# Splitting the input-drive and output-projection matmuls of the tensor engine into two column ranges spread over more steps of the recurrence

A Trainium2 kernel in raw Bass, reviewed for correctness before it was run.

## The reference

~~~python
import numpy as np
import jax
import jax.numpy as jnp
def _softmax(x, axis=-1):
    return jax.nn.softmax(x, axis=axis)
def _gelu(x):
    return jax.nn.gelu(x, approximate=True)
def _silu(x):
    return jax.nn.silu(x)
def _sigmoid(x):
    return jax.nn.sigmoid(x)
def _layernorm(x, axis=-1, eps=1e-05):
    m = jnp.mean(x, axis=axis, keepdims=True)
    v = jnp.var(x, axis=axis, keepdims=True)
    return (x - m) / jnp.sqrt(v + eps)
def _scatter_add(tgt, idx, src, axis=0):
    return tgt.at[idx].add(src)
def _segment_sum(src, seg, n):
    return jax.ops.segment_sum(src, seg, n)
kernel_name = 'mk_cond_resid_d2_seqx_r4_eb8187'
def setup_inputs(seed: int=0):
    np.random.seed(seed)
    _w = jnp.asarray
    def _rec_inputs():
        import jax
        import jax.numpy as jnp
        _rk = jax.random.key(seed)
        x = -0.0003929 + 0.9999 * jax.random.normal(jax.random.fold_in(_rk, 1), (16, 256, 256), jnp.float32)
        _lenS = 256 - jax.random.randint(jax.random.fold_in(_rk, 7), (16,), 0, max(1, 256 // 4) + 1, jnp.int32)
        _lenS2 = 256 - jax.random.randint(jax.random.fold_in(_rk, 8), (16,), 0, max(1, 256 // 4) + 1, jnp.int32)
        cond_1024 = 0.00061147 + 0.102565 * jax.random.normal(jax.random.fold_in(_rk, 11), (16, 256), jnp.float32)
        return (x, cond_1024)
    x, cond_1024 = _rec_inputs()
    def _L0_cond_setup():
        import jax, jax.numpy as jnp
        import numpy as np
        key = jax.random.key(seed)
        ks = jax.random.split(key, 8)
        B, L, D, N, K = (4, 1024, 256, 64, 4)
        return {'x': jax.random.normal(ks[0], (B, L, D), dtype=jnp.float32), 'conv_w': jax.random.normal(ks[1], (K, 1, D), dtype=jnp.float32) * 0.1, 'conv_b': jnp.zeros((D,), dtype=jnp.float32), 'Wp': jax.random.normal(ks[2], (D, 2 * N), dtype=jnp.float32) * (1.0 / np.sqrt(D)), 'bp': jnp.zeros((2 * N,), dtype=jnp.float32), 'Ws': jax.random.normal(ks[3], (D, N), dtype=jnp.float32) * (1.0 / np.sqrt(D)), 'bs': jnp.zeros((N,), dtype=jnp.float32), 'A_log': jax.random.normal(ks[4], (N,), dtype=jnp.float32) * 0.02, 'dt_log': jax.random.normal(ks[5], (N,), dtype=jnp.float32) * 0.02, 'Wo': jax.random.normal(ks[6], (N, D), dtype=jnp.float32) * (1.0 / np.sqrt(N)), 'bo': jnp.zeros((D,), dtype=jnp.float32)}
    _L0_cond_all = _L0_cond_setup()
    _L0_cond_in = {k: v for k, v in _L0_cond_all.items() if k in ('conv_b', 'Wp', 'bp', 'Ws', 'bs', 'A_log', 'dt_log', 'Wo', 'bo')}
    del _L0_cond_all
    def _L1_cond_setup():
        import jax, jax.numpy as jnp
        import numpy as np
        import math
        N, T, D, H = (128, 128, 256, 256)
        key = jax.random.key(seed)
        k1, k2, k3, k4 = jax.random.split(key, 4)
        x = jax.random.normal(k1, (N, T, D), dtype=jnp.float32)
        h0 = jax.random.normal(k2, (N, H), dtype=jnp.float32)
        Wx = jax.random.normal(k3, (D, H), dtype=jnp.float32) / math.sqrt(D)
        Wh = jax.random.normal(k4, (H, H), dtype=jnp.float32) / math.sqrt(H)
        b = jnp.zeros((H,), dtype=jnp.float32)
        return {'x': x, 'h0': h0, 'Wx': Wx, 'Wh': Wh, 'b': b}
    _L1_cond_all = _L1_cond_setup()
    _L1_cond_in = {k: v for k, v in _L1_cond_all.items() if k in ('Wx', 'Wh', 'b')}
    del _L1_cond_all
    return {'x': x, 'cond_1024': cond_1024, 'L0_cond_conv_b': _L0_cond_in['conv_b'], 'L0_cond_Wp': _L0_cond_in['Wp'], 'L0_cond_bp': _L0_cond_in['bp'], 'L0_cond_Ws': _L0_cond_in['Ws'], 'L0_cond_bs': _L0_cond_in['bs'], 'L0_cond_A_log': _L0_cond_in['A_log'], 'L0_cond_dt_log': _L0_cond_in['dt_log'], 'L0_cond_Wo': _L0_cond_in['Wo'], 'L0_cond_bo': _L0_cond_in['bo'], 'L1_cond_Wx': _L1_cond_in['Wx'], 'L1_cond_Wh': _L1_cond_in['Wh'], 'L1_cond_b': _L1_cond_in['b']}
def reference(x, cond_1024, L0_cond_conv_b, L0_cond_Wp, L0_cond_bp, L0_cond_Ws, L0_cond_bs, L0_cond_A_log, L0_cond_dt_log, L0_cond_Wo, L0_cond_bo, L1_cond_Wx, L1_cond_Wh, L1_cond_b):
    import jax
    import jax.numpy as jnp
    def _L0_cond_ref(x, conv_w, conv_b, Wp, bp, Ws, bs, A_log, dt_log, Wo, bo):
        import jax, jax.numpy as jnp
        import numpy as np
        B, L, D = x.shape
        K = conv_w.shape[0]
        N = Ws.shape[1]
        x_pad = jnp.pad(x, ((0, 0), (K - 1, 0), (0, 0)))
        conv = conv_b + sum((x_pad[:, k:k + L, :] * conv_w[k, 0] for k in range(K)))
        proj = conv @ Wp + bp
        B_t = jax.nn.softplus(proj[..., :N])
        C_t = jnp.tanh(proj[..., N:])
        u = x @ Ws + bs
        A = -jax.nn.softplus(A_log)
        dt = jax.nn.softplus(dt_log)
        decay = 1.0 + dt * A
        def step(state, inputs):
            u_t, b_t, c_t = inputs
            state = decay * state + dt * b_t * u_t
            return (state, c_t * state)
        init = jnp.zeros((B, N), dtype=x.dtype)
        xs = tuple((jnp.swapaxes(a, 0, 1) for a in (u, B_t, C_t)))
        _, ys = jax.lax.scan(step, init, xs, unroll=4)
        y = jnp.swapaxes(ys, 0, 1)
        return y @ Wo + bo
    def _L1_cond_ref(x, h0, Wx, Wh, b):
        import jax, jax.numpy as jnp
        import numpy as np
        import math
        N, T, D, H = (128, 128, 256, 256)
        xW = jnp.einsum('ntd,dh->nth', x, Wx) + b
        def step(h_prev, xw_t):
            h_next = jnp.tanh(h_prev @ Wh + xw_t)
            return (h_next, h_next)
        _, hs = jax.lax.scan(step, h0, jnp.swapaxes(xW, 0, 1))
        return jnp.swapaxes(hs, 0, 1)
    x = x + _L0_cond_ref(x, cond_1024[:, None, :], L0_cond_conv_b, L0_cond_Wp, L0_cond_bp, L0_cond_Ws, L0_cond_bs, L0_cond_A_log, L0_cond_dt_log, L0_cond_Wo, L0_cond_bo)
    x = x + _L1_cond_ref(x, cond_1024, L1_cond_Wx, L1_cond_Wh, L1_cond_b)
    return x
_drawn_inputs = setup_inputs
def setup_inputs(seed=0):
    import zlib
    import numpy as np
    out = dict(_drawn_inputs(seed))
    spreads = {'L0_cond_conv_b': (0.0, 0.1),
     'L0_cond_bp': (0.0, 0.1),
     'L0_cond_bs': (0.0, 0.1),
     'L0_cond_bo': (0.0, 0.1),
     'L1_cond_b': (0.0, 0.1)}
    factors = {'L0_cond_A_log': 22.436, 'L0_cond_dt_log': 8.0}
    for name, (base, spread) in spreads.items():
        noise = np.random.default_rng([zlib.crc32(name.encode()), seed]).standard_normal(out[name].shape)
        drawn = base * np.exp(spread * noise) if base else spread * noise
        out[name] = jnp.asarray(drawn.astype(out[name].dtype))
    for name, factor in factors.items():
        out[name] = (out[name] * factor).astype(out[name].dtype)
    return out
~~~

## The kernel before

This version passed the check below.

Parts that the change does not touch are left out, as marked.

~~~python
import concourse.bass as bass
from concourse import mybir
from contextlib import ExitStack
FP32 = mybir.dt.float32
BF16 = mybir.dt.bfloat16
ACT = mybir.ActivationFunctionType
ALU = mybir.AluOpType
SQUARE_SCALE = 0.5188665390014648
LOG1P = [(-0.042396362870931625, 0.8761447668075562), (-0.7386612892150879, 0.7267640233039856),
         (-1.2038626670837402, 0.11630015820264816), (0.5237411260604858, 0.29748833179473877)]
class Chunk:
    def __init__(self, lap, at):
        self.lap, self.at = lap, at
    def __add__(self, d):
        return Chunk(self.lap, self.at + d)
    def count(self, per_chunk, plus):
        v = per_chunk * self.at + plus
        return v if isinstance(self.lap, int) else self.lap * (4 * per_chunk) + v
    def laps(self, per_lap, plus=0):
        v = per_lap * (self.at // 4 + 1 + plus)
        return v if isinstance(self.lap, int) else self.lap * per_lap + v
    @property
    def slot(self):
        return self.at % 4
    @property
    def pair(self):
        return self.at % 2
def build(nc, x, cond, conv_b, Wp, bp, Ws, bs, A_log, dt_log, Wo, bo, Wx, Wh, b, out):
    B, L, D = x.shape
    N = Ws.shape[1]
    TAPS = B
    P = 128
    HALVES = D // P
    STEPS = 16
    COLS = STEPS * B
    CHUNKS = L // STEPS
    RING = 4
    HALO = (TAPS - 1) * B
    TILE_T = P // B
    TILES = COLS // P
    BH = B // 2
    POOL_TAPS = 8
    PE_TAPS = {1: (6, 4), 2: (3, 3)}
    FIRST_POOL_TAPS = {1: (4, 4), 2: (5, 5)}
    FIRST_LOOPED, LAPS = 1, 3
    assert CHUNKS == FIRST_LOOPED + RING * LAPS + 3 and 2 * N == P and TILES == 2 and HALVES == 2
    ctx = ExitStack()
    with ctx:
        def sb(name, shape, dt=FP32):
            return ctx.enter_context(nc.sbuf_tensor(name, shape, dt))
        def pb(name, shape):
            return ctx.enter_context(nc.psum_tensor(name, shape, FP32))
        def sem(name):
            return ctx.enter_context(nc.semaphore(name))
        MOST = max(max(taps) for taps in PE_TAPS.values())
        Wp_sb = sb("Wp_sb", [P, HALVES, 2 * N])
        Ws_sb = sb("Ws_sb", [P, HALVES, N])
        Wx_sb = sb("Wx_sb", [P, HALVES, D])
        Wh_sb = sb("Wh_sb", [P, HALVES, D])
        Wh_rest = sb("Wh_rest", [P, HALVES, D])
        Wh_parts = sb("Wh_parts", [P, 3, HALVES, D], BF16)
        diagonals = sb("diagonals", [P, HALVES, MOST, P])
        Wo_bo = sb("Wo_bo", [N + 1, D])
        Wo_boT = sb("Wo_boT", [P, HALVES, N + 1])
        Wox = sb("Wox", [N + 1, D])
# ... lines 66 to 99 left out
        state = sb("state", [P, 2, BH, STEPS])
        yT = sb("yT", [N + 1, RING, COLS])
        hT = sb("hT", [P, RING, HALVES, COLS])
        h_rest = sb("h_rest", [P, 2, HALVES, B])
        h_last = sb("h_last", [P, 2, HALVES, B], BF16)
        out_rows = sb("out_rows", [P, RING, D])
        rec_ps = [pb(f"rec_ps{q}", [P, HALVES, 512]) for q in range(2)]
        xt_ps = pb("xt_ps", [P, 512])
        proj_ps = pb("proj_ps", [P, 512])
        out_ps = [pb(f"out_ps{j}", [P, 512]) for j in range(TILES)]
        w_in = {n: sem("in_" + n) for n in ("Wp", "Ws", "Wx", "Wh", "Wo", "bo", "b", "cond", "conv_b", "vectors")}
        rows_in = [sem(f"rows_in{r}") for r in range(RING)]
# ... lines 112 to 157 left out
        SPLITS = 4
        CLEARED = 4
        FIRST_AT = dict(project=3, transposes=0, evacuate=2, absolutes=5, exponential=6, squares={7: (0, 1), 8: (2, 3)},
                        relus=9, inputs=10, tanhs=11,
                        tail={7: (0,), 8: (1,), 9: (2,), 10: (3, 4), 11: (5, 6), 12: (7,), 13: (8, 9)})
        USUAL_AT = dict(project=0, transposes=4, evacuate=6, absolutes=2, exponential=3,
                        squares={4: (0,), 5: (1,), 6: (2,), 7: (3,)}, relus=8, inputs=9, tanhs=10,
                        tail={5: (0,), 6: (1,), 7: (2,), 8: (3,), 9: (4,), 10: (5,), 11: (6, 7), 12: (8, 9)})
        CARRIED = 7
        CHAIN = len(LOG1P) + 4
# ... lines 168 to 175 left out
        PRODUCTS = HALVES * POOL_TAPS
        SUMS = HALVES * (POOL_TAPS - 1)
        FIRST_SUMS = sum(FIRST_POOL_TAPS[1]) + sum(FIRST_POOL_TAPS[2])
# ... lines 179 to 203 left out
        def _(sp):
            def load(dst, c, done):
                for j in range(TILES):
                    sp.dma_start(dst[:, c.slot, j, :], rows_of(x, c, j)).then_inc(done[c.slot], 16)
            sp.dma_start(cond_rows[0:B, :], cond).then_inc(w_in["cond"], 16)
            load(x_rows, Chunk(0, 0), rows_in)
# ... lines 210 to 228 left out
        def _(pool):
# ... lines 230 to 233 left out
            pool.affine_select(out=ident[:, :], in_=ident[:, :], compare_op=ALU.not_equal, fill=1.0,
                               base=0, pattern=[[-1, P]], channel_multiplier=1).then_inc(ident_ready, 1)
            pool.dma_start(Wx_sb[:, :, :], Wx.rearrange("(k p) n -> p k n", p=P)).then_inc(w_in["Wx"], 16)
            pool.dma_start(Ws_sb[:, :, :], Ws.rearrange("(k p) n -> p k n", p=P)).then_inc(w_in["Ws"], 16)
            pool.dma_start(Wo_bo[0:N, :], Wo).then_inc(w_in["Wo"], 16)
            pool.dma_start(Wo_bo[N:N + 1, :], bo.rearrange("(o n) -> o n", o=1)).then_inc(w_in["bo"], 16)
            pool.dma_start(b_row[N:N + 1, :], b.rearrange("(o n) -> o n", o=1)).then_inc(w_in["b"], 16)
            def add_taps(c, h, k, first=1):
# ... lines 242 to 245 left out
                else:
                    pool.wait_ge(pool_base[h], c.count(1, 0))
                acc = pool_conv[:, c.pair, h, :]
                ins = pool.tensor_tensor(acc, acc, products[:, product_slot(c, h, k), :], ALU.add)
                ins.then_inc(pool_step, 1)
# ... lines 251 to 270 left out
            windows(pool, window)
        packed = [(0, slice(0, N)), (1, slice(N, P))]
        def unpacked(ap, half):
            return ap.rearrange("p (t b) -> p b t", b=B)[:, half * BH:(half + 1) * BH, :]
        @block.scalar
        def _(act):
# ... lines 277 to 282 left out
            act.wait_ge(taps_ps_ready, 1)
            nc.scalar.activation(columns[:, 0:after], out_ps[0][:, 0:after], ACT.Copy).then_inc(taps_ready, 1)
            def store(c, j):
                k = 2 * c.pair + j
                act.wait_ge(out_ready, c.count(TILES, j + 1))
                act.dma_start(rows_of(out, c, j), out_rows[:, k, :]).then_inc(stored[k], 16)
            def evacuate(c, h):
                if h == 0:
                    act.wait_ge(xt_ps_ready, c.count(1, 1))
                first = HALO + COLS * c.slot
                nc.scalar.activation(xT[:, h, first:first + COLS], xt_ps[:, h * COLS:(h + 1) * COLS],
                                     ACT.Copy).then_inc(xt_ready, 1)
# ... lines 295 to 298 left out
            def from_diagonals(n, h):
                act.wait_ge(diagonal_sums, (n - 1) * HALVES + h + 1)
                nc.scalar.activation(pool_conv[:, n % 2, h, :], rec_ps[1][:, h, (n - 1) * COLS:n * COLS], ACT.Identity,
                                     bias=conv_bT[:, h:h + 1]).then_inc(pool_base[h], 1)
            def multiply(c, h, k):
                at = HALO + COLS * c.slot + (k - TAPS + 1) * B
                src = xT[:, h, at:at + COLS]
                weight = taps[:, h, k:k + 1]
                if k == 0:
                    act.wait_ge(xt_ready, c.count(HALVES, h + 1))
                    if c.slot == 0 and c.at >= RING:
                        act.wait_ge(halo_ready, c.laps(HALVES, -1))
                    act.wait_ge(conv_ready[h], c.count(1, -1))
                    nc.scalar.activation(pool_conv[:, c.pair, h, :], src, ACT.Identity, scale=weight,
                                         bias=conv_bT[:, h:h + 1]).then_inc(pool_base[h], 1)
                    return
# ... lines 315 to 320 left out
            FIRST_PRODUCTS = [(n, h, PE_TAPS[n][h] + k) for n in PE_TAPS for h in range(HALVES)
# ... lines 322 to 350 left out
            def tanhs(c):
                for half, rows in packed:
                    last = nc.scalar.activation(c_tanh[rows, :, :], unpacked(proj_ps[N:P, 0:COLS], half),
                                                ACT.Tanh, bias=bp_col[N:P, :])
                    last.then_inc(tanh_ready, 1)
            evacuate(Chunk(0, 0), 0)
            evacuate(Chunk(0, 0), 1)
            act.wait_ge(vectors_ps_ready, 1)
            nc.scalar.activation(columns[:, after:], out_ps[1][:, 0:4], ACT.Copy).then_inc(vectors_ready, 1)
            act.wait_ge(taps_ready, 1)
            nc.scalar.activation(hT[:, RING - 1, :, COLS - B:COLS], taps[:, :, 0:TAPS], ACT.Copy).then_inc(h_ready, 1)
            act.wait_ge(vectors_ready, 1)
            nc.scalar.activation(logs_abs[:, :], logs, ACT.Abs).then_inc(logs_act, 1)
            evacuate(Chunk(0, 1), 0)
            act.wait_ge(logs_act, 1)
            nc.scalar.activation(logs_exp[:, :], logs_abs[:, :], ACT.Exp, scale=-1.0).then_inc(logs_act, 1)
            evacuate(Chunk(0, 1), 1)
            act.wait_ge(logs_act, 2)
            for i in range(len(LOG1P)):
                nc.scalar.activation(logs_squares[:, i, :], logs_exp[:, :], ACT.Square, scale=SQUARE_SCALE,
                                     bias=shifts[:, i:i + 1]).then_inc(logs_act, 1)
            act.wait_ge(w_in["Wh"], 16)
            nc.scalar.activation(Wh_parts[:, 0, :, :], Wh_sb[:, :, :], ACT.Copy).then_inc(split, 1)
            multiply_first(0, 4)
            act.wait_ge(split, 2)
            nc.scalar.activation(Wh_parts[:, 1, :, :], Wh_rest[:, :, :], ACT.Copy).then_inc(split, 1)
            from_diagonals(1, 0)
            inputs(Chunk(0, 0))
            act.wait_ge(WoT_ps_ready, 1)
            nc.scalar.activation(Wo_boT[:, :, :], out_ps[1][:, 4:4 + HALVES * (N + 1)].rearrange("p (k n) -> p k n", k=HALVES),
                                 ACT.Copy).then_inc(WoT_ready, 1)
            multiply_first(4, 6)
            from_diagonals(1, 1)
            absolutes(Chunk(0, 0))
            exponential(Chunk(0, 0))
            squares(Chunk(0, 0), (0, 1))
            multiply_first(6, 7)
            squares(Chunk(0, 0), (2, 3))
            evacuate(Chunk(0, 2), 0)
            evacuate(Chunk(0, 2), 1)
            relus(Chunk(0, 0))
            tanhs(Chunk(0, 0))
            multiply_first(7, 8)
            act.wait_ge(Wox_ps_ready, 1)
            nc.scalar.activation(Wox[:, :], out_ps[0][0:N + 1, 0:D], ACT.Copy).then_inc(Wox_copied, 1)
            multiply_first(8, 10)
            from_diagonals(2, 0)
            multiply_first(10, 11)
            from_diagonals(2, 1)
            multiply_first(11, 12)
            FIRST_PRODUCTS_AT = [1, 1, 1, 1, 1, 1, 1, 1, 1, 1, 1, 1, 1, 1, 1, 0]
            BEFORE = 12
            assert BEFORE + sum(FIRST_PRODUCTS_AT) == len(FIRST_PRODUCTS)
            def window(c, w):
                for s in range(STEPS):
                    act.wait_ge(mm_ready, c.count(STEPS, s + 1))
                    cols = slice(s * B, (s + 1) * B)
                    nc.scalar.activation(hT[:, c.slot, :, cols], rec_ps[c.pair][:, :, cols], ACT.Tanh).then_inc(h_ready, 1)
                    at = FIRST_AT if w == 0 else USUAL_AT
                    if exists(w, 1):
                        n = c + 1
                        if s == at["absolutes"]:
                            absolutes(n)
                        if s == at["exponential"]:
                            exponential(n)
                        squares(n, at["squares"].get(s, ()))
                        if s == at["relus"]:
                            relus(n)
                        if s == at["inputs"]:
                            inputs(n)
                        if s == at["tanhs"]:
                            tanhs(n)
                    if w == 0:
                        multiply_first(BEFORE + sum(FIRST_PRODUCTS_AT[:s]), BEFORE + sum(FIRST_PRODUCTS_AT[:s + 1]))
                    elif exists(w, 2) and s < CARRIED - 1:
                        for i in range(PRODUCTS - CARRIED + (s + 1 if s else 0), PRODUCTS - CARRIED + s + 2):
                            multiply(c + 2, i // POOL_TAPS, i % POOL_TAPS)
                    if exists(w, 3):
                        if s - at["evacuate"] in (0, 1):
                            evacuate(c + 3, s - at["evacuate"])
                        if w != 0 and s >= CARRIED:
                            multiply(c + 3, (s - CARRIED) // POOL_TAPS, (s - CARRIED) % POOL_TAPS)
                        if (c + 3).slot == RING - 1 and s in (14, 15):
                            history(c + 3, s - 14)
                    if exists(w, -1) and s == 11:
                        store(c + -1, 1)
                    if exists(w, -1) and s == 1:
                        store(c + -1, 0)
            windows(act, window)
            store(Chunk(0, CHUNKS - 1), 0)
            store(Chunk(0, CHUNKS - 1), 1)
        @block.tensor
        def _(pe):
            def transposes(c, j):
                if j == 0:
                    pe.wait_ge(rows_in[c.slot], c.laps(16 * TILES))
                    if c.at >= 1:
                        pe.wait_ge(xt_ready, c.count(HALVES, 0))
                for h in range(HALVES):
                    last = nc.tensor.transpose(xt_ps[:, h * COLS + j * P:h * COLS + (j + 1) * P],
                                               x_rows[:, c.slot, j, h * P:(h + 1) * P], ident[:, :])
                if j == TILES - 1:
                    last.then_inc(xt_ps_ready, 1)
            def xT_of(c, h):
                first = HALO + COLS * c.slot
                return xT[:, h, first:first + COLS]
            def diagonal_taps(n, h):
                pe.wait_ge(diagonals_ready, h + 1)
                pe.wait_ge(xt_ready, n * HALVES + h + 1)
                if n > 1:
                    pe.wait_ge(pool_base[h], n - 1)
                for k in range(PE_TAPS[n][h]):
                    at = HALO + n * COLS + (k - TAPS + 1) * B
                    last = nc.tensor.matmul(rec_ps[1][:, h, (n - 1) * COLS:n * COLS], diagonals[:, h, k, :],
                                            xT[:, h, at:at + COLS], start=k == 0, stop=k == PE_TAPS[n][h] - 1)
                last.then_inc(diagonal_sums, 1)
            def inputs(c, k):
                if k == 0 and c.at >= 1:
                    pe.wait_ge(tanh_ready, c.count(2, 0))
                pe.wait_ge(xt_ready, c.count(HALVES, k + 1))
                nc.tensor.matmul(proj_ps[0:N, COLS:2 * COLS], Ws_sb[:, k, :], xT_of(c, k),
                                 start=k == 0, stop=k == HALVES - 1)
            def project(c, k):
                if k == 0 and c.at == 0 and isinstance(c.lap, int):
                    pe.wait_ge(u_ready, 2)
                pe.wait_ge(conv_ready[k], c.count(1, 1))
                last = nc.tensor.matmul(proj_ps[:, 0:COLS], Wp_sb[:, k, :], conv[:, c.pair, k, :],
                                        start=k == 0, stop=k == HALVES - 1)
                if k == HALVES - 1:
                    last.then_inc(proj_ready, 1)
            def drive_x(c, m, k):
                if c.at == 1 and isinstance(c.lap, int) and k == 0:
                    pe.wait_ge(pool_base[m], 2)
                nc.tensor.matmul(rec_ps[c.pair][:, m, 0:COLS], Wx_sb[:, k, m * P:(m + 1) * P], xT_of(c, k),
                                 start=k == 0, stop=False, skip_group_check=True)
            def drive_y(c, m):
                if m == 0:
                    pe.wait_ge(y_ready, c.count(2, 2))
                nc.tensor.matmul(rec_ps[c.pair][:, m, 0:COLS], Wox[:, m * P:(m + 1) * P], yT[:, c.slot, :],
                                 start=False, stop=False, skip_group_check=True)
            def out_y(c, j):
                nc.tensor.matmul(out_ps[j][:, 0:D], yT[:, c.slot, j * P:(j + 1) * P], Wo_bo[:, :],
                                 start=True, stop=False, skip_group_check=True)
            def out_h(c, j):
                pe.wait_ge(h_ready, c.count(STEPS, (j + 1) * TILE_T + 1))
                for m in range(HALVES):
                    last = nc.tensor.matmul(out_ps[j][:, m * P:(m + 1) * P],
                                            hT[:, c.slot, m, j * P:(j + 1) * P], ident[:, :],
                                            is_transpose=True,
                                            start=False, stop=True, skip_group_check=True)
                last.then_inc(out_ps_ready, 1)
            def twice(bank):
                return bank.rearrange("p (d n) -> p d n", d=2)
            def step(c, s):
                before = c if s else c + -1
                col = (s - 1) % STEPS * B
                h = [hT[:, before.slot, k, col:col + B] for k in range(HALVES)]
                parts = [[v.bitcast(BF16)[:, 1::2] for v in h],
                         [h_rest[:, s % 2, k, :].bitcast(BF16)[:, 1::2] for k in range(HALVES)],
                         [h_last[:, s % 2, k, :] for k in range(HALVES)]]
                ready = [h_ready, rest_ready, last_ready]
                for p in range(3):
                    pe.wait_ge(ready[p], c.count(STEPS, s + 1))
                    for m in range(HALVES):
                        for k in range(HALVES):
                            for a in range(3 - p):
                                last = nc.tensor.matmul(twice(rec_ps[c.pair][:, m, :])[:, :, s * B:(s + 1) * B],
                                                        Wh_parts[:, a, k, m * P:(m + 1) * P],
                                                        parts[p][k].unsqueeze(1).broadcast_to([P, 2, B]),
                                                        start=False, stop=p == 2 and k == 1, skip_group_check=True)
                last.then_inc(mm_ready, 1)
            pe.wait_ge(ident_ready, 2)
            pe.wait_ge(w_in["cond"], 16)
            pe.wait_ge(w_in["conv_b"], 16)
            for h in range(HALVES):
                last = nc.tensor.transpose(out_ps[0][:, h * (TAPS + 1):(h + 1) * (TAPS + 1)],
                                           cond_rows[:, h * P:(h + 1) * P], ident[0:B + 1, 0:B + 1])
            last.then_inc(taps_ps_ready, 1)
            transposes(Chunk(0, 0), 0)
            transposes(Chunk(0, 0), 1)
            pe.wait_ge(w_in["vectors"], 16 * 4)
            nc.tensor.transpose(out_ps[1][:, 0:1], bp_row[:, :], ident[0:1, 0:1])
            for rows in range(2):
                last = nc.tensor.matmul(out_ps[1][rows * N:(rows + 1) * N, 1:4], n_rows[:, :],
                                        ident[0:3, 0:3], start=True, stop=True)
            last.then_inc(vectors_ps_ready, 1)
            transposes(Chunk(0, 1), 0)
            transposes(Chunk(0, 1), 1)
            pe.wait_ge(w_in["Wo"], 16)
            pe.wait_ge(w_in["bo"], 16)
            pe.wait_ge(vectors_ready, 1)
            for h in range(HALVES):
                last = nc.tensor.transpose(out_ps[1][:, 4 + h * (N + 1):4 + (h + 1) * (N + 1)], Wo_bo[:, h * P:(h + 1) * P],
                                           ident[0:N + 1, 0:N + 1])
            last.then_inc(WoT_ps_ready, 1)
            pe.wait_ge(w_in["Ws"], 16)
            for k in range(HALVES):
                inputs(Chunk(0, 0), k)
            diagonal_taps(1, 0)
            diagonal_taps(1, 1)
            pe.wait_ge(w_in["Wp"], 16)
            for k in range(HALVES):
                project(Chunk(0, 0), k)
            transposes(Chunk(0, 2), 0)
            transposes(Chunk(0, 2), 1)
            pe.wait_ge(w_in["Wx"], 16)
            pe.wait_ge(WoT_ready, 1)
            pe.wait_ge(taps_ready, 1)
            for k in range(HALVES):
                last = nc.tensor.matmul(out_ps[0][0:N + 1, 0:D], Wo_boT[:, k, :], Wx_sb[:, k, :],
                                        start=k == 0, stop=k == HALVES - 1)
            last.then_inc(Wox_ps_ready, 1)
            for m in range(HALVES):
                for k in range(HALVES):
                    drive_x(Chunk(0, 0), m, k)
            diagonal_taps(2, 0)
            diagonal_taps(2, 1)
            pe.wait_ge(Wox_ready, 1)
            pe.wait_ge(cleared, CLEARED)
            for m in range(HALVES):
                drive_y(Chunk(0, 0), m)
            pe.wait_ge(split, SPLITS)
            DRIVE_X_AT = (6, 7, 8, 9)
            def window(c, w):
                for s in range(STEPS):
                    step(c, s)
                    at = FIRST_AT if w == 0 else USUAL_AT
                    if exists(w, 3) and s - at["transposes"] in (0, 1):
                        transposes(c + 3, s - at["transposes"])
                    if w == 0:
                        if s in (1, 2):
                            inputs(c + 1, s - 1)
                        elif s - at["project"] in (0, 1):
                            project(c + 1, s - at["project"])
                        elif s in DRIVE_X_AT:
                            i = DRIVE_X_AT.index(s)
                            drive_x(c + 1, i // 2, i % 2)
                        elif s in (12, 13):
                            inputs(c + 2, s - 12)
                        elif s >= 14:
                            drive_y(c + 1, s - 14)
                    elif exists(w, 1):
                        n = c + 1
                        if s - at["project"] in (0, 1):
                            project(n, s - at["project"])
                        elif 6 <= s < 10:
                            drive_x(n, (s - 6) // 2, s % 2)
                        elif s >= 14:
                            drive_y(n, s - 14)
                        if exists(w, 2) and s in (12, 13):
                            inputs(c + 2, s - 12)
                    if exists(w, -1):
                        if s == 2:
                            out_y(c + -1, 1)
                        if s == 3:
                            out_h(c + -1, 1)
                    if s == 10:
                        out_y(c, 0)
                    if s == 11:
                        out_h(c, 0)
            windows(pe, window)
            out_y(Chunk(0, CHUNKS - 1), 1)
            out_h(Chunk(0, CHUNKS - 1), 1)
        @block.vector
        def _(dve):
            for k in range(RING):
                dve.sem_inc(stored[k], 16)
            nc.vector.memset(yT[N:N + 1, :, :], 1.0).then_inc(cleared, 1)
            nc.vector.memset(decays[:, :, 1:], 1.0).then_inc(cleared, 1)
            nc.vector.memset(decays[:, :, 0], 0.0).then_inc(cleared, 1)
            nc.vector.memset(state[:, 1, :, :], 0.0).then_inc(cleared, 1)
            def first_taps(h, k):
                start = (TAPS - 1 - k) * B
                acc = conv[:, 0, h, start:COLS]
                src = xT[:, h, HALO:HALO + COLS - start]
                weight = taps[:, h, k:k + 1]
                if k == TAPS - 1:
                    dve.wait_ge(xt_ready, h + 1)
                    ins = nc.vector.tensor_scalar(acc, src, weight, conv_bT[:, h:h + 1], ALU.mult, ALU.add)
                else:
                    dve.wait_ge(conv_step[h], TAPS - 1 - k)
                    ins = nc.vector.scalar_tensor_tensor(out=acc, in0=src, scalar=weight, in1=acc,
                                                         op0=ALU.mult, op1=ALU.add)
                ins.then_inc(conv_step[h] if k else conv_ready[h], 1)
            def taps_of(c, h, k):
                acc = conv[:, c.pair, h, :]
                at = HALO + COLS * c.slot + (k - TAPS + 1) * B
                src = xT[:, h, at:at + COLS]
                weight = taps[:, h, k:k + 1]
                if k == dve_first(c, h):
                    if c.slot == 0 and c.at >= RING:
                        dve.wait_ge(halo_ready, c.laps(HALVES, -1))
                    dve.wait_ge(pool_step, sums_before(c, h, k - 1)(1))
                    so_far = pool_conv[:, c.pair, h, :]
                else:
                    dve.wait_ge(conv_step[h], dve_taps_before(c, h, k))
                    so_far = acc
                ins = nc.vector.scalar_tensor_tensor(out=acc, in0=src, scalar=weight, in1=so_far,
                                                     op0=ALU.mult, op1=ALU.add)
                ins.then_inc(conv_ready[h] if k == TAPS - 1 else conv_step[h], 1)
            def tail(c, i):
                n = len(LOG1P)
                s_now, s_old = state[:, c.pair, :, :], state[:, 1 - c.pair, :, :]
                if 0 < i <= CHAIN:
                    dve.wait_ge(tail_step, c.count(CHAIN, i))
                if i < n:
                    dve.wait_ge(squares_ready, c.count(n, i + 1))
                    so_far = drive if i else z_exp
                    nc.vector.scalar_tensor_tensor(out=drive[:, :, :], in0=z_squares[:, i, :, :], scalar=LOG1P[i][1],
                                                   in1=so_far[:, :, :], op0=ALU.add, op1=ALU.mult).then_inc(tail_step, 1)
                elif i == n:
                    dve.wait_ge(relu_ready, c.count(2, 2))
                    nc.vector.tensor_tensor(drive[:, :, :], drive[:, :, :], z_relu[:, :, :], ALU.add).then_inc(tail_step, 1)
                elif i == n + 1:
                    dve.wait_ge(u_ready, c.count(2, 2))
                    nc.vector.tensor_tensor(drive[:, :, :], drive[:, :, :], u_sb[:, :, :], ALU.mult).then_inc(tail_step, 1)
                elif i == n + 2:
                    nc.vector.scalar_tensor_tensor(out=drive[:, :, 0], in0=s_old[:, :, STEPS - 1], scalar=decay[:, :],
                                                   in1=drive[:, :, 0], op0=ALU.mult, op1=ALU.add).then_inc(tail_step, 1)
                elif i == n + 3:
                    nc.vector.tensor_tensor_scan(s_now.rearrange("p b t -> p (b t)"),
                                                 decays[:, :, :].rearrange("p b t -> p (b t)"),
                                                 drive[:, :, :].rearrange("p b t -> p (b t)"),
                                                 0.0, ALU.mult, ALU.add).then_inc(tail_step, 1)
                else:
                    half = i - CHAIN
                    rows = packed[half][1]
                    if half == 0:
                        dve.wait_ge(tanh_ready, c.count(2, 2))
                    nc.vector.scalar_tensor_tensor(out=unpacked(yT[0:N, c.slot, :], half), in0=c_tanh[rows, :, :],
                                                   scalar=logs_sp[rows, 1:2], in1=s_now[rows, :, :],
                                                   op0=ALU.mult, op1=ALU.mult).then_inc(y_ready, 1)
            TAIL = CHAIN + 2
            def state_parts(g, h, q):
                dve.wait_ge(h_ready, g)
                rest = h_rest[:, q, :, :]
                nc.vector.tensor_tensor(rest, h, h.bitcast(BF16)[:, :, 1::2], ALU.subtract).then_inc(rest_ready, 1)
                dve.wait_ge(rest_ready, g)
                nc.vector.tensor_tensor(h_last[:, q, :, :], rest, rest.bitcast(BF16)[:, :, 1::2],
                                        ALU.subtract).then_inc(last_ready, 1)
            def add_x(c, j):
                k = 2 * c.pair + j
                dve.wait_ge(out_ps_ready, c.count(TILES, j + 1))
                if j == 0:
                    dve.wait_ge(again_in[c.slot], c.laps(16 * TILES))
                dve.wait_ge(stored[k], stores_before(c))
                nc.vector.tensor_tensor(out_rows[:, k, :], out_ps[j][:, 0:D], x_again[:, c.slot, j, :],
                                        ALU.add).then_inc(out_ready, 1)
            dve.wait_ge(taps_ready, 1)
            dve.wait_ge(cleared, CLEARED)
            n_factors = len(LOG1P)
            def set_up(i):
                if i:
                    dve.wait_ge(consts, i)
                if i < n_factors:
                    dve.wait_ge(logs_act, i + 3)
                    so_far = logs_sp if i else logs_exp
                    ins = nc.vector.scalar_tensor_tensor(out=logs_sp[:, :], in0=logs_squares[:, i, :], scalar=LOG1P[i][1],
                                                         in1=so_far[:, :], op0=ALU.add, op1=ALU.mult)
                elif i == n_factors:
                    ins = nc.vector.scalar_tensor_tensor(out=logs_sp[:, :], in0=logs, scalar=0.0, in1=logs_sp[:, :],
                                                         op0=ALU.max, op1=ALU.add)
                elif i == n_factors + 1:
                    ins = nc.vector.tensor_tensor(dt_A[:, :], logs_sp[:, 0:1], logs_sp[:, 1:2], ALU.mult)
                elif i == n_factors + 2:
                    ins = nc.vector.tensor_scalar(decay[:, :], dt_A[:, :], -1.0, 1.0, ALU.mult, ALU.add)
                elif i == n_factors + 3:
                    ins = nc.vector.tensor_scalar(decays[:, :, :], decays[:, :, :], decay[:, :], None, ALU.mult)
                ins.then_inc(consts, 1)
            SET_UP = n_factors + 4
            for k in reversed(range(TAPS)):
                for h in range(HALVES):
                    first_taps(h, k)
            dve.wait_ge(vectors_ready, 1)
            for i in range(SET_UP):
                set_up(i)
            dve.wait_ge(consts, SET_UP)
            state_parts(1, hT[:, RING - 1, :, COLS - B:COLS], 0)
            a, b_taps, c_taps, d_taps = [[(n, h, k) for k in range(dve_first(Chunk(0, n), h), TAPS)]
                                         for n in PE_TAPS for h in range(HALVES)]
            FIRST_TAPS = a + b_taps[:6] + [b_taps[6], c_taps[0], b_taps[7], c_taps[1], c_taps[2], c_taps[3]]
            for i in range(4):
                FIRST_TAPS += [c_taps[4 + i], d_taps[i]]
            FIRST_TAPS += d_taps[4:]
            IN_TAIL = 4
            FIRST_TAPS_AT = [8, 2, 2, 2, 2, 1, 1, 2, 2, 2, 2, 1, 1, 1, 1, 0, 0]
            assert sum(FIRST_TAPS_AT) == len(FIRST_TAPS)
            for i in range(TAIL):
                tail(Chunk(0, 0), i)
                if 1 <= i <= IN_TAIL:
# ... lines 741 to 746 left out
            TAPS_AT = [(1, 0)] * 7 + [(0, 1)] * 5 + [(0, 0), (0, 1), (1, 1), (0, 1)]
            assert [sum(n[h] for n in TAPS_AT) for h in range(HALVES)] == [TAPS - POOL_TAPS] * HALVES
            def window(c, w):
                tap = [POOL_TAPS] * HALVES
                for s in range(STEPS):
                    state_parts(c.count(STEPS, s + 2), hT[:, c.slot, :, s * B:(s + 1) * B], (s + 1) % 2)
                    steps_of_tail = (FIRST_AT if w == 0 else USUAL_AT)["tail"].get(s, ()) if exists(w, 1) else ()
                    for i in steps_of_tail[:1]:
                        tail(c + 1, i)
# ... lines 756 to 771 left out
def kernel(x, cond_1024, L0_cond_conv_b, L0_cond_Wp, L0_cond_bp, L0_cond_Ws, L0_cond_bs, L0_cond_A_log,
# ... lines 773 to 781 left out
    for name, a in given.items():
        a = np.ascontiguousarray(a)
        arrays[f"in_{name}"] = a
        args[name] = nc.dram_tensor(f"in_{name}", a.shape, mybir.dt.from_np(a.dtype), kind="ExternalInput").ap()
    args["out"] = nc.dram_tensor("out_dram", x.shape, FP32, kind="ExternalOutput").ap()
# ... lines 787 to 790 left out
~~~

## The change

The tensor engine fills the gaps between recurrence steps with matmuls for neighbouring chunks, and the full 256-column ones are long. The change cuts `drive_x` and `out_y` into a `MAIN` part of 216 columns and a `REST` part of 40. `MAIN` stays in its old step. The `REST` parts of `drive_x` go to steps 3 to 5, and those of `out_y` to the step after `MAIN`, just before `out_h`.

~~~diff
--- before.py
+++ after.py
@@ -477,20 +477,21 @@
                 last = nc.tensor.matmul(proj_ps[:, 0:COLS], Wp_sb[:, k, :], conv[:, c.pair, k, :],
                                         start=k == 0, stop=k == HALVES - 1)
                 if k == HALVES - 1:
                     last.then_inc(proj_ready, 1)
-            def drive_x(c, m, k):
+            MAIN, REST = slice(0, 216), slice(216, 256)
+            def drive_x(c, m, k, cols=slice(0, COLS)):
                 if c.at == 1 and isinstance(c.lap, int) and k == 0:
                     pe.wait_ge(pool_base[m], 2)
-                nc.tensor.matmul(rec_ps[c.pair][:, m, 0:COLS], Wx_sb[:, k, m * P:(m + 1) * P], xT_of(c, k),
+                nc.tensor.matmul(rec_ps[c.pair][:, m, cols], Wx_sb[:, k, m * P:(m + 1) * P], xT_of(c, k)[:, cols],
                                  start=k == 0, stop=False, skip_group_check=True)
             def drive_y(c, m):
                 if m == 0:
                     pe.wait_ge(y_ready, c.count(2, 2))
                 nc.tensor.matmul(rec_ps[c.pair][:, m, 0:COLS], Wox[:, m * P:(m + 1) * P], yT[:, c.slot, :],
                                  start=False, stop=False, skip_group_check=True)
-            def out_y(c, j):
-                nc.tensor.matmul(out_ps[j][:, 0:D], yT[:, c.slot, j * P:(j + 1) * P], Wo_bo[:, :],
+            def out_y(c, j, cols=slice(0, D)):
+                nc.tensor.matmul(out_ps[j][:, cols], yT[:, c.slot, j * P:(j + 1) * P], Wo_bo[:, cols],
                                  start=True, stop=False, skip_group_check=True)
             def out_h(c, j):
                 pe.wait_ge(h_ready, c.count(STEPS, (j + 1) * TILE_T + 1))
                 for m in range(HALVES):
@@ -593,21 +594,25 @@
                         n = c + 1
                         if s - at["project"] in (0, 1):
                             project(n, s - at["project"])
                         elif 6 <= s < 10:
-                            drive_x(n, (s - 6) // 2, s % 2)
+                            drive_x(n, (s - 6) // 2, s % 2, MAIN)
                         elif s >= 14:
                             drive_y(n, s - 14)
+                        for m, k in {3: [(0, 0)], 4: [(0, 1), (1, 0)], 5: [(1, 1)]}.get(s, ()):
+                            drive_x(n, m, k, REST)
                         if exists(w, 2) and s in (12, 13):
                             inputs(c + 2, s - 12)
                     if exists(w, -1):
                         if s == 2:
-                            out_y(c + -1, 1)
+                            out_y(c + -1, 1, MAIN)
                         if s == 3:
+                            out_y(c + -1, 1, REST)
                             out_h(c + -1, 1)
                     if s == 10:
-                        out_y(c, 0)
+                        out_y(c, 0, MAIN)
                     if s == 11:
+                        out_y(c, 0, REST)
                         out_h(c, 0)
             windows(pe, window)
             out_y(Chunk(0, CHUNKS - 1), 1)
             out_h(Chunk(0, CHUNKS - 1), 1)
~~~

## The check

The check is the build for the chip, then a run in the instruction-level simulator with its race detector on. The run must end, and the outputs must be finite and agree with the reference within bounds. The ways it can end:

A. it passes
B. a data race: two accesses to the same memory (SBUF, PSUM or DRAM) that nothing orders, a PSUM bank conflict among them
C. a semaphore race: a wait that different increments can meet, or an increment or clear that is not ordered with a wait and can change what the wait sees
D. deadlock or hang: instructions wait on each other for ever, whether the build finds the cycle, the simulator stops, or the run times out
E. NaN or inf turns up in an output or on the way
F. wrong values: finite, but they differ from the reference by more than the check allows
G. a read of memory that was never written or still holds another tile's data, or an access out of bounds
H. the build refuses the kernel: no space, an operand or instruction that the hardware rules do not allow, or a check of the builder such as low-precision accumulation
I. the chip stops the program with an error

## The review, before the run

**Ordering of `rec_ps`.** `REST` for chunk n = c+1 writes `rec_ps[n.pair]` from s = 3, where `MAIN` starts at s = 6. The last reader of that pair is the ScalarE Tanh of chunk c-1, step 15. `step(c, 0)` has already waited for it with `pe.wait_ge(ready[p], c.count(STEPS, s + 1))`, which is `h_ready` ≥ 16c+1. The earlier write is therefore ordered. The `from_diagonals` reads of `rec_ps[1]` concern only window 0, which keeps the default columns.

**Operands.** `xT_of(n, k)` was already read by `inputs(c + 2, s - 12)` in the previous window, behind `xt_ready`. `Wx_sb` was waited for during set-up. Both are safe.

**Ordering of `out_ps`.** The `out_y` `REST` part runs later than `MAIN` and before `out_h` on the same in-order engine. VectorE reads the bank only after `out_ps_ready`, which the last transpose of `out_h` raises. No new race or bank conflict appears.

**Semaphores.** No increment or wait is added or removed. The extra `drive_x` calls reach its wait only for `c.at == 1` with an integer lap, which is window 0. Counts are unchanged over all 16 chunks, so there is no new hang.

**Shapes.** 216 + 40 = 256 covers `COLS` and `D`. Output and moving slices agree and stay in one bank. The tail calls to `out_y` keep the full range.

**Accumulation state: the place of least trust.** `rec_ps[q]` is `[P, HALVES, 512]` fp32, so each m is exactly one 2 KiB bank. `out_ps[j]` is also one bank. The Trainium skill's PSUM page says that a starting matmul clears the written-bits of the whole bank in the quadrants it writes, not only of its own columns. Data stays, but the next non-starting matmul overwrites wherever the bit is clear.

Trace `drive_x` for m = 0 in any window with w ≥ 1 that has a next chunk:
- s = 3: `REST` k = 0, `start=True`, sets bits on columns 216:256.
- s = 4: `REST` k = 1 adds, so those columns hold x·Wx.
- s = 6: `MAIN` k = 0 has `start=k == 0` true again. It clears the whole bank and sets bits only on 0:216.
- s = 7: `MAIN` k = 1 adds on 0:216.
- s = 14: `drive_y` writes 0:256 with `start=False`. Columns 0:216 add. Columns 216:256 have clear bits, so x·Wx is replaced by the y term.

Bank m = 1 follows the same course through s = 4, 5, 8, 9 and 15. With B = 16, columns 216:256 are half the batch at step 13 and all of steps 14 and 15. Those steps lose a drive of order 1 inside the tanh, and the wrong h carries into the next chunk.

Trace `out_y`:
- `MAIN` starts and sets bits on 0:216.
- `REST` starts in the same bank, clears them all and sets only 216:256.
- `out_h` transposes fp32 with `start=False` into 0:128 and 128:256. The old version relied on these adding.
- Columns 0:216 now have clear bits, so h overwrites y·Wo + bo there. Only 216:256 keep the sum.

This hits every tile except the final chunk's j = 1, which uses the unsplit call. Output becomes x + h in 216 of 256 columns, without the first residual term.

Every overwritten value is finite. `skip_group_check=True` on these matmuls turns off the group check, so that check should not object. A cure would be to start only on the first matmul issued in each bank: `REST` k = 0 for `drive_x`, `MAIN` for `out_y`.

The remaining doubt is whether the simulator clears bits bank-wide. If it cleared only the addressed columns, the split would be harmless. The earlier code never starts a second group in a bank while another still has to accumulate.

A 9%, B 2%, C 1%, D 1%, E 1%, F 83%, G 1%, H 2%, I 0%.

Forecast: F

## The result

The version gave wrong values.

~~~text
output 0 (16, 256, 256): relative error 2.907e-01 (under 2e-2 is asked for); farthest at (2, 142, 209): -0.5986311435699463 for 1.866097331047058
~~~

## The repair

A later version passed the same check. Against the failing version:

~~~diff
--- before.py
+++ after.py
@@ -472,32 +472,32 @@
                                  start=k == 0, stop=k == HALVES - 1)
             def project(c, k):
                 if k == 0 and c.at == 0 and isinstance(c.lap, int):
                     pe.wait_ge(u_ready, 2)
                 pe.wait_ge(conv_ready[k], c.count(1, 1))
                 last = nc.tensor.matmul(proj_ps[:, 0:COLS], Wp_sb[:, k, :], conv[:, c.pair, k, :],
                                         start=k == 0, stop=k == HALVES - 1)
                 if k == HALVES - 1:
                     last.then_inc(proj_ready, 1)
-            MAIN, REST = slice(0, 216), slice(216, 256)
-            def drive_x(c, m, k, cols=slice(0, COLS)):
+            ALL, MAIN, REST = slice(0, 256), slice(0, 216), slice(216, 256)
+            def drive_x(c, m, k, cols=ALL, start=None):
                 if c.at == 1 and isinstance(c.lap, int) and k == 0:
                     pe.wait_ge(pool_base[m], 2)
                 nc.tensor.matmul(rec_ps[c.pair][:, m, cols], Wx_sb[:, k, m * P:(m + 1) * P], xT_of(c, k)[:, cols],
-                                 start=k == 0, stop=False, skip_group_check=True)
+                                 start=k == 0 if start is None else start, stop=False, skip_group_check=True)
             def drive_y(c, m):
                 if m == 0:
                     pe.wait_ge(y_ready, c.count(2, 2))
                 nc.tensor.matmul(rec_ps[c.pair][:, m, 0:COLS], Wox[:, m * P:(m + 1) * P], yT[:, c.slot, :],
                                  start=False, stop=False, skip_group_check=True)
-            def out_y(c, j, cols=slice(0, D)):
+            def out_y(c, j, cols=ALL):
                 nc.tensor.matmul(out_ps[j][:, cols], yT[:, c.slot, j * P:(j + 1) * P], Wo_bo[:, cols],
-                                 start=True, stop=False, skip_group_check=True)
+                                 start=cols != REST, stop=False, skip_group_check=True)
             def out_h(c, j):
                 pe.wait_ge(h_ready, c.count(STEPS, (j + 1) * TILE_T + 1))
                 for m in range(HALVES):
                     last = nc.tensor.matmul(out_ps[j][:, m * P:(m + 1) * P],
                                             hT[:, c.slot, m, j * P:(j + 1) * P], ident[:, :],
                                             is_transpose=True,
                                             start=False, stop=True, skip_group_check=True)
                 last.then_inc(out_ps_ready, 1)
             def twice(bank):
@@ -589,23 +589,26 @@
                         elif s in (12, 13):
                             inputs(c + 2, s - 12)
                         elif s >= 14:
                             drive_y(c + 1, s - 14)
                     elif exists(w, 1):
                         n = c + 1
                         if s - at["project"] in (0, 1):
                             project(n, s - at["project"])
                         elif 6 <= s < 10:
-                            drive_x(n, (s - 6) // 2, s % 2, MAIN)
+                            if s < 8:
+                                drive_x(n, 0, s - 6, MAIN, start=False)
+                            else:
+                                drive_x(n, 1, s - 8)
                         elif s >= 14:
                             drive_y(n, s - 14)
-                        for m, k in {3: [(0, 0)], 4: [(0, 1), (1, 0)], 5: [(1, 1)]}.get(s, ()):
-                            drive_x(n, m, k, REST)
+                        if s in (4, 5):
+                            drive_x(n, 0, s - 4, REST, start=s == 4)
                         if exists(w, 2) and s in (12, 13):
                             inputs(c + 2, s - 12)
                     if exists(w, -1):
                         if s == 2:
                             out_y(c + -1, 1, MAIN)
                         if s == 3:
                             out_y(c + -1, 1, REST)
                             out_h(c + -1, 1)
                     if s == 10:
~~~

## Which parts matter

Each of these was run through the same check:

- only the part of the repair at lines 481 to 482 (from `MAIN, REST = slice(0, 216), slice(216, 256)`) of the failing version: gave wrong values, as before
- the repair without its part at lines 486 to 486 (from `start=k == 0, stop=False, skip_group_check=True)`) of the failing version: gave wrong values ("output 0 (16, 256, 256): relative error 1.543e-01 (under 2e-2 is asked for); farthest at (6, 159, 91): 0.7069099545478821 for -1.1954931020736694")
- the repair without its part at lines 492 to 494 (from `def out_y(c, j, cols=slice(0, D)):`) of the failing version: gave wrong values ("output 0 (16, 256, 256): relative error 1.927e-01 (under 2e-2 is asked for); farthest at (11, 231, 157): 2.121246814727783 for 3.645872116088867")
- the repair without its part at lines 598 to 602 (from `drive_x(n, (s - 6) // 2, s % 2, MAIN)`) of the failing version: gave wrong values ("output 0 (16, 256, 256): relative error 2.176e-01 (under 2e-2 is asked for); farthest at (13, 79, 1): 1.2634668350219727 for -0.6493167877197266")

## Why

**Fault.** Two matmuls with `start=True` are issued into one PSUM bank while the first group still has to accumulate. After the change this happens in two places.

The Trainium skill's PSUM page gives the rule. A starting matmul clears the written-bits of the whole 2 KiB bank in the quadrants it writes, not only those of its own columns. The data stays, but the next non-starting matmul overwrites wherever the bit is clear.

**`drive_x`.** Each `rec_ps[q][:, m, :]` is 512 fp32, which is one bank. For m = 0:
- `REST` k = 0 at s = 3 starts, and k = 1 at s = 4 adds.
- `MAIN` k = 0 at s = 6 starts again through `start=k == 0` and clears the bits of 216:256.
- `drive_y` at s = 14 has `start=False`. It adds on 0:216 but replaces x·Wx on 216:256.

m = 1 goes the same way. With B = 16, those columns are half of step 13 and all of steps 14 and 15.

**`out_y`.** `MAIN` starts, then `REST` starts in the same bank and clears the bits of 0:216. The transposes of `out_h` then overwrite y·Wo + bo there instead of adding to it.

**The message.** The farthest element (2, 142, 209) is step 14 of chunk 8. Its drive column is 14·16 + 2 = 226, inside `REST`, and its output column 209 is inside `MAIN`, so both faults reach it. The gap is about 2.46. A change in a tanh stays below 2, so the lost drive alone cannot make that gap.

**Repair.** There are two independent faults, and the runs separate them.
- `start=cols != REST` cures `out_y`. `REST` no longer clears; it finds the bits that `MAIN`'s start cleared and overwrites. With everything but this part the error is 1.927e-01. Its farthest point (11, 231, 157) is step 7, outside the drive's `REST` columns, and at an output column below 216.
- `start=k == 0 if start is None else start`, together with `drive_x(n, 0, s - 6, MAIN, start=False)` and `start=s == 4` on `REST`, cures `drive_x`. Only the first matmul in the bank starts, and `MAIN` k = 0 overwrites through clear bits. Without line 486 the error is 1.543e-01, farthest at (6, 159, 91): step 15, column 246, and m = 0, the only half the repair still splits. Without lines 598 to 602 it is 2.176e-01, farthest at (13, 79, 1): step 15, column 253.

Each of these parts is needed. They restore the sums and do not quiet a check.

Lines 481 to 482 alone change nothing. They only supply `ALL` and the `start` parameter that the other lines use.

Leaving m = 1 unsplit (`drive_x(n, 1, s - 8)`) and moving `REST` from steps 3–5 to steps 4–5 follow no correctness need that the rule shows. By the rule, m = 1 could stay split if its `MAIN` also passed `start=False` (not run). Why the repair leaves it whole is not settled.

No run reads the bits directly. The bank-wide clear rests on the page and on the positions of the errors.

## On a chip

Yes. The PSUM page reports, as measured on trn2, that a second starting matmul in one bank and quadrant makes the first group's next matmul overwrite its partial sum with no error raised, so the lost x·Wx drive would be silently wrong there too. For `out_y` the harm also assumes that the fp32 transposes of `out_h` add on the chip, which the code relies on and the page does not state outright.

## The review in hindsight

The review was right. The deciding step was to list every matmul into one bank in step order with its `start` flag: "`MAIN` k = 0 has `start=k == 0` true again. It clears the whole bank and sets bits only on 0:216." It then followed the clear bits of 216:256 to the next matmul on those columns, `drive_y` with `start=False`, and did the same for `out_y` and `out_h`.

The repair runs bear out that these are two separate faults and that each alone fails the check. The cure it proposed, "`REST` k = 0 for `drive_x`, `MAIN` for `out_y`" as the only starting matmuls, is the one the passing version uses for the banks it still splits.

It left 9% for a simulator that clears only the addressed columns. The failing runs, with farthest errors inside the predicted columns, speak against that.

## What to carry to other kernels

When one accumulating matmul is split by columns and one piece still has to accumulate when another piece is issued into its bank and quadrant, check that, of all the pieces, only the first matmul issued into that bank and quadrant starts. The other piece's first matmul should not start: if no matmul has written its columns since that start, it finds clear bits and overwrites, which is what it needs.

List the writes to each bank in issue order across all steps, because the pieces may sit several steps apart and the loss appears only at the next accumulating write to the cleared columns. `skip_group_check=True` stood on these matmuls, and the mistake came out only as finite wrong values.
